# Expert loop: ScalarE keeps a copy of the per-row metadata, VectorE steps reordered, early pick sums split across pairs

A Trainium2 kernel in raw Bass, reviewed for correctness before it was run.

## The reference

~~~python
import numpy as np
import jax
import jax.numpy as jnp
def _softmax(x, axis=-1):
    return jax.nn.softmax(x, axis=axis)
def _gelu(x):
    return jax.nn.gelu(x, approximate=True)
def _silu(x):
    return jax.nn.silu(x)
def _sigmoid(x):
    return jax.nn.sigmoid(x)
def _layernorm(x, axis=-1, eps=1e-05):
    m = jnp.mean(x, axis=axis, keepdims=True)
    v = jnp.var(x, axis=axis, keepdims=True)
    return (x - m) / jnp.sqrt(v + eps)
def _scatter_add(tgt, idx, src, axis=0):
    return tgt.at[idx].add(src)
def _segment_sum(src, seg, n):
    return jax.ops.segment_sum(src, seg, n)
kernel_name = 'mk_seq_postln_d1_jaxref_r4_1978d0'
def setup_inputs(seed: int=0):
    np.random.seed(seed)
    _w = jnp.asarray
    def _L0_attn_setup():
        import jax, jax.numpy as jnp
        import numpy as np
        import math
        B, S, DM, H = (4, 1024, 256, 16)
        HD = DM // H
        key = jax.random.key(seed)
        ks = jax.random.split(key, 5)
        def xavier(k, shape):
            bound = math.sqrt(6.0 / (shape[0] + shape[1]))
            return jax.random.uniform(k, shape, jnp.float32, -bound, bound)
        return {'x': jax.random.normal(ks[0], (B, S, DM), jnp.float32), 'Wq': xavier(ks[1], (DM, DM)), 'Wk': xavier(ks[2], (DM, DM)), 'Wv': xavier(ks[3], (DM, DM)), 'Wfc': xavier(ks[4], (DM, DM))}
    _L0_attn_in = _L0_attn_setup()
    def _L0_ffn_setup():
        import jax, jax.numpy as jnp
        import numpy as np
        from jax import lax
        B, S, H = (2, 256, 256)
        I = 128
        E = 32
        TOP_K = 4
        N_GROUP = 4
        TOPK_GROUP = 2
        SCALE = 2.5
        N_SHARED = 2
        SH_I = I * N_SHARED
        def _route(tokens, router_weight, router_bias):
            logits = tokens.astype(jnp.float32) @ router_weight.astype(jnp.float32).T
            scores = jax.nn.sigmoid(logits)
            sfc = scores + router_bias[None, :]
            T = tokens.shape[0]
            grp = sfc.reshape(T, N_GROUP, E // N_GROUP)
            group_scores = lax.top_k(grp, 2)[0].sum(-1)
            _, gidx = lax.top_k(group_scores, TOPK_GROUP)
            gmask = jax.nn.one_hot(gidx, N_GROUP, dtype=sfc.dtype).sum(1)
            smask = jnp.broadcast_to(gmask[:, :, None], (T, N_GROUP, E // N_GROUP)).reshape(T, E)
            tmp = jnp.where(smask > 0, sfc, 0.0)
            _, topk_idx = lax.top_k(tmp, TOP_K)
            topk_w = jnp.take_along_axis(scores, topk_idx, axis=1)
            topk_w = topk_w / (topk_w.sum(-1, keepdims=True) + 1e-20)
            topk_w = topk_w * SCALE
            return (topk_idx, topk_w)
        key = jax.random.key(seed)
        ks = jax.random.split(key, 10)
        std = 0.02
        return {'hidden_states': jax.random.normal(ks[0], (B, S, H), jnp.float32), 'router_weight': jax.random.normal(ks[1], (E, H), jnp.float32) * std, 'router_bias': jnp.zeros((E,), jnp.float32), 'gate_w': jax.random.normal(ks[2], (E, I, H), jnp.float32) * std, 'up_w': jax.random.normal(ks[3], (E, I, H), jnp.float32) * std, 'down_w': jax.random.normal(ks[4], (E, H, I), jnp.float32) * std, 'shared_gate_w': jax.random.normal(ks[5], (SH_I, H), jnp.float32) * std, 'shared_up_w': jax.random.normal(ks[6], (SH_I, H), jnp.float32) * std, 'shared_down_w': jax.random.normal(ks[7], (H, SH_I), jnp.float32) * std}
    _L0_ffn_in = _L0_ffn_setup()
    _d = {'L0_attn_x': _L0_attn_in['x'], 'L0_attn_Wq': _L0_attn_in['Wq'], 'L0_attn_Wk': _L0_attn_in['Wk'], 'L0_attn_Wv': _L0_attn_in['Wv'], 'L0_attn_Wfc': _L0_attn_in['Wfc'], 'L0_ffn_router_weight': _L0_ffn_in['router_weight'], 'L0_ffn_router_bias': _L0_ffn_in['router_bias'], 'L0_ffn_gate_w': _L0_ffn_in['gate_w'], 'L0_ffn_up_w': _L0_ffn_in['up_w'], 'L0_ffn_down_w': _L0_ffn_in['down_w'], 'L0_ffn_shared_gate_w': _L0_ffn_in['shared_gate_w'], 'L0_ffn_shared_up_w': _L0_ffn_in['shared_up_w'], 'L0_ffn_shared_down_w': _L0_ffn_in['shared_down_w']}
    _x0 = _d['L0_attn_x']
    _d['L0_attn_x'] = jax.random.normal(jax.random.fold_in(jax.random.key(seed), 1), (4, 1024, 256), dtype=_x0.dtype)
    del _x0
    return _d
def reference(L0_attn_x, L0_attn_Wq, L0_attn_Wk, L0_attn_Wv, L0_attn_Wfc, L0_ffn_router_weight, L0_ffn_router_bias, L0_ffn_gate_w, L0_ffn_up_w, L0_ffn_down_w, L0_ffn_shared_gate_w, L0_ffn_shared_up_w, L0_ffn_shared_down_w):
    def _L0_attn_ref(x, Wq, Wk, Wv, Wfc):
        import jax, jax.numpy as jnp
        import numpy as np
        import math
        B, S, DM, H = (4, 1024, 256, 16)
        HD = DM // H
        b, s, dm = x.shape
        h, hd = (H, dm // H)
        Q = (x @ Wq.T).reshape(b, s, h, hd)
        K = (x @ Wk.T).reshape(b, s, h, hd)
        V = (x @ Wv.T).reshape(b, s, h, hd)
        scores = jnp.einsum('bshd,bstd->bsht', Q, K) / math.sqrt(hd)
        attn = jax.nn.softmax(scores, axis=-1)
        out = jnp.einsum('bsht,bstd->bshd', attn, V).reshape(b, s, dm)
        return out @ Wfc.T
    def _L0_ffn_ref(hidden_states, router_weight, router_bias, gate_w, up_w, down_w, shared_gate_w, shared_up_w, shared_down_w):
        import jax, jax.numpy as jnp
        import numpy as np
        from jax import lax
        B, S, H = (2, 256, 256)
        I = 128
        E = 32
        TOP_K = 4
        N_GROUP = 4
        TOPK_GROUP = 2
        SCALE = 2.5
        N_SHARED = 2
        SH_I = I * N_SHARED
        def _route(tokens, router_weight, router_bias):
            logits = tokens.astype(jnp.float32) @ router_weight.astype(jnp.float32).T
            scores = jax.nn.sigmoid(logits)
            sfc = scores + router_bias[None, :]
            T = tokens.shape[0]
            grp = sfc.reshape(T, N_GROUP, E // N_GROUP)
            group_scores = lax.top_k(grp, 2)[0].sum(-1)
            _, gidx = lax.top_k(group_scores, TOPK_GROUP)
            gmask = jax.nn.one_hot(gidx, N_GROUP, dtype=sfc.dtype).sum(1)
            smask = jnp.broadcast_to(gmask[:, :, None], (T, N_GROUP, E // N_GROUP)).reshape(T, E)
            tmp = jnp.where(smask > 0, sfc, 0.0)
            _, topk_idx = lax.top_k(tmp, TOP_K)
            topk_w = jnp.take_along_axis(scores, topk_idx, axis=1)
            topk_w = topk_w / (topk_w.sum(-1, keepdims=True) + 1e-20)
            topk_w = topk_w * SCALE
            return (topk_idx, topk_w)
        tokens = hidden_states.reshape(-1, H)
        topk_idx, topk_w = _route(tokens, router_weight, router_bias)
        gate_vals = jax.nn.silu(jnp.einsum('th,eih->tei', tokens, gate_w))
        up_vals = jnp.einsum('th,eih->tei', tokens, up_w)
        hidden_vals = gate_vals * up_vals
        expert_out = jnp.einsum('tei,ehi->teh', hidden_vals, down_w)
        sel = jnp.take_along_axis(expert_out, topk_idx[:, :, None], axis=1)
        mixed = (sel * topk_w[:, :, None].astype(sel.dtype)).sum(1)
        mixed = mixed.reshape(hidden_states.shape)
        sg = jax.nn.silu(jnp.einsum('bsh,ih->bsi', hidden_states, shared_gate_w))
        su = jnp.einsum('bsh,ih->bsi', hidden_states, shared_up_w)
        shared = jnp.einsum('bsi,hi->bsh', sg * su, shared_down_w)
        return mixed + shared
    x = L0_attn_x
    x = _layernorm(x + _L0_attn_ref(x, L0_attn_Wq, L0_attn_Wk, L0_attn_Wv, L0_attn_Wfc), axis=-1)
    x = _layernorm(x + _L0_ffn_ref(x, L0_ffn_router_weight, L0_ffn_router_bias, L0_ffn_gate_w, L0_ffn_up_w, L0_ffn_down_w, L0_ffn_shared_gate_w, L0_ffn_shared_up_w, L0_ffn_shared_down_w), axis=-1)
    return x
_drawn_inputs = setup_inputs
def setup_inputs(seed=0):
    import zlib
    import numpy as np
    out = dict(_drawn_inputs(seed))
    spreads = {'L0_ffn_router_bias': (0.0, 0.51)}
    factors = {'L0_ffn_router_weight': 4.564,
     'L0_ffn_gate_w': 3.824,
     'L0_ffn_up_w': 3.778,
     'L0_ffn_down_w': 3.778,
     'L0_ffn_shared_gate_w': 3.405,
     'L0_ffn_shared_up_w': 3.363,
     'L0_ffn_shared_down_w': 3.368}
    for name, (base, spread) in spreads.items():
        noise = np.random.default_rng([zlib.crc32(name.encode()), seed]).standard_normal(out[name].shape)
        drawn = base * np.exp(spread * noise) if base else spread * noise
        out[name] = jnp.asarray(drawn.astype(out[name].dtype))
    for name, factor in factors.items():
        out[name] = (out[name] * factor).astype(out[name].dtype)
    return out
~~~

## The kernel before

This version passed the check below.

Parts that the change does not touch are left out, as marked.

~~~python
from contextlib import ExitStack
import concourse.bass as bass
from concourse import mybir
F32 = mybir.dt.float32
BF16 = mybir.dt.bfloat16
U32 = mybir.dt.uint32
I32 = mybir.dt.int32
ALU = mybir.AluOpType
ACT = mybir.ActivationFunctionType
AX = mybir.AxisListType.X
P = 128
NTOK, DM = 4096, 256
NT = NTOK // P
KC = DM // P
NH = 16
HD = DM // NH
NE, EI = 32, 128
TOPK, NGROUP = 4, 4
GSZ = NE // NGROUP
SHI = 256
SCALE = 2.5
EPS = 1e-5
CT = 512
CH = NTOK // CT
TPC = CT // P
SLOT = 8
GRP = CT // SLOT
QB, KB = 2, 4
HALF = 2
SUP = GRP // 4 // HALF
FIRST_CHUNKS = 4
FIRST_TILES = FIRST_CHUNKS * TPC
CLASSES = FIRST_CHUNKS + 2
VE = CLASSES * NE
GATE_BANKS = ((6, 7), (0, 1))
VALUE_BANKS = OUT_BANKS = (4, 5)
LOGITS_BANK = 3
COUNT_BANKS = (4, 4, 4, 7, 4, 4, 4, 5)
DOWN_BANKS = ((5, 4), (5, 4), (5, 4), (5, 4), (5, 4))
X1T = 4
DOWN_AT_ONCE = 5
SUM_BANKS = {4: 6, 5: 0, 6: 2, 7: 4}
ROW = DM + 8
ID, WT = DM, DM + 1
QUAD = 4
MAXTILES = NTOK * TOPK // P + NE - 1
EBITS = 5
assert NE == 1 << EBITS
SLOTS = 2 * P
PADS = SLOTS + SLOTS // QUAD
REGION = NTOK + P
XROWS = NE * REGION + P + QUAD * P
PAD_PARTS = 4
assert CH == 8
NOWHERE = 1 << 18
# ... lines 56 to 59 left out
SUM_LAG = 3
SUM_GROUPS = FIRST_TILES
SUM_START = SUM_GROUPS + 1
for _t in range(FIRST_TILES):
    assert SUM_START - _t + SUM_LAG <= groups_behind(_t // TPC)
LATE_GROUPS = groups_behind(FIRST_CHUNKS)
COUNTED_FROM = SUM_START + SUM_LAG + 2
assert LATE_GROUPS == 4 and NTOK * TOPK // P // QUAD > COUNTED_FROM
def chunk(n):
    return 0 <= n < CH
def build(nc, xT, x, wqkv, wfc, wr, rbias, wsgu, wsd, wgu, wd, out):
    xs = nc.dram_tensor("expert_rows", [XROWS, ROW], F32).ap()
    z = nc.dram_tensor("pick_rows", [TOPK * NTOK, DM], F32).ap()
    q_slots = nc.dram_tensor("q_slots", [CH, SLOT, DM, GRP], F32).ap()
    k_slots = nc.dram_tensor("k_slots", [CH, SLOT, DM, GRP], F32).ap()
    v_slots = nc.dram_tensor("v_slots", [CH, SLOT, DM, GRP], F32).ap()
    o_slots = nc.dram_tensor("o_slots", [CH, SLOT, DM, GRP], F32).ap()
    with ExitStack() as ctx:
        def sb(name, shape, dt=F32):
            return ctx.enter_context(nc.sbuf_tensor(name, shape, dt))
        def bank(name):
            return ctx.enter_context(nc.psum_tensor(name, [P, 512], F32))
        def sem(name):
            return ctx.enter_context(nc.semaphore(name))
# ... lines 84 to 120 left out
        PT = over(wgu_sb, 14336, HALF, 512)
        O_sb = over(wgu_sb, 15360, HD * GRP)
        xT_sb = [over(wd_sb, i * 1024, KC, CT) for i in range(2)]
        QT = over(wd_sb, 2048, KC, CT)
        KT = over(wd_sb, 3072, KC, CT)
        VT = over(wd_sb, 4096, KC, CT)
        OT = [over(wd_sb, 5120 + i * 1024, KC, CT) for i in range(2)]
        WD_EARLY, GU_EARLY = 5120 // DM, 6144 // (KC * 2 * EI)
# ... lines 129 to 131 left out
        WD_LAST = 7168 // DM
# ... lines 133 to 178 left out
        region_e = sb("region_e", [P, NE])
        behind_u = over(prod, 0, VE).bitcast(U32)
        whole_u = over(prod, VE, VE).bitcast(U32)
        whole = over(prod, 2 * VE, VE + NE)
        ends = over(prod, 3 * VE + NE, NE)
        first_row = over(prod, 3 * VE + 2 * NE, VE + NE)
        lens = over(prod, 4 * VE + 3 * NE, VE)
        tend = over(prod, 5 * VE + 3 * NE, VE)
        past = over(prod, 6 * VE + 3 * NE, 2, VE)
        pend = over(prod, 8 * VE + 3 * NE, 2, VE)
        assert 10 * VE + 3 * NE <= 2048
        jump = over(wfc_sb.rearrange("p k c -> p (k c)"), 0, VE)
        ones_v = over(wfc_sb.rearrange("p k c -> p (k c)"), VE, VE)
        slot_e = sb("slot_e", [P, 2])
        slot_u = sb("slot_u", [P, 2], U32)
        slot_m = sb("slot_m", [P, 2], U32)
        slot_first = sb("slot_first", [P, 2])
        slot_base = sb("slot_base", [P, 2])
        slot_row = sb("slot_row", [P, 4])
        tab = sb("tab", [1, PADS + 8], I32)
        pack = [sb(f"pack{i}", [1, SLOTS // QUAD]) for i in range(2)]
        packed = sb("packed", [1, SLOTS // QUAD], U32)
        before = sb("before", [1, SLOTS // QUAD], U32)
        quadf = sb("quadf", [P, 1], U32)
        ids_last = sb("ids_last", [P, 2], U32)
        ids = [sb(f"ids{i}", [P, 2], U32) for i in range(2)]
        meta = [sb(f"meta{i}", [P, 2, 2]) for i in range(2)]
        xtT = [over(prod, i * 2 * DM, 2 * KC * P) for i in range(2)]
        y_sb = [over(prod, (4 + 2 * i) * DM, 2, DM) for i in range(2)]
        xt = [over(prod, 8 * DM + i * 2 * ROW, 2, ROW) for i in range(2)]
        y_last = over(prod, 8 * DM, 2, DM)
        cth = [over(prod, 8 * DM + 4 * ROW + i * 2 * P, 2 * P) for i in range(2)]
        hT = [over(prod, 8 * DM + 4 * ROW + (4 + 2 * i) * P, 2 * P) for i in range(2)]
        ws = [over(prod, 8 * DM + 4 * ROW + 8 * P + i * 2 * KC * 2 * EI, 2, KC * 2 * EI) for i in range(2)]
        early_z = wsgu_sb.rearrange("p k c -> p (k c)")
        early_sum = wqkv_sb.rearrange("p k c -> p (k c)")[:, 2 * CT:2 * CT + 2 * DM]
        zt = {g: over(wgu_sb, (g - 5) * TPC * TOPK * DM, TPC * TOPK, DM).rearrange("p (t k) c -> p t k c", k=TOPK)
              for g in range(FIRST_CHUNKS + 1, CH)}
        zt[FIRST_CHUNKS] = over(stage.rearrange("p t k r -> p (t k r)"), 0, TPC * TOPK, DM)\
            .rearrange("p (t k) c -> p t k c", k=TOPK)
        banks = [bank(f"bank{i}") for i in range(8)]
        tr_ps = banks[4]
        SEMS = """xT_loaded0 xT_loaded1 x_loaded0 x_loaded1 qkv_w small_w big_w consts pads cast zeros bits masks
        q_wr k_wr v_wr o_wr q_rd k_rd v_rd o_rd
        proj_ready evac s_ready smax qk_shift exp_ready p_sum p_rec p_norm pT ptx_ready o_ready o_copied
        y_ready res_ready st mvs veps_ready rstd_ready nmean_ready x1_ready
        x1T_ps x1T_copied logits_ready eneg_ready gu_ready th_ready gth_ready hs_ready sd_ready sx_ready
        route onehot_ready idw_ready staged rank_ready rk pos_ready scat0 scat1 scat2 scat3
        b tabT tab_ready
        xt0 xt1 cX_ps cX_copied cmeta ws_ready ids_ready cgu_ps cth_ready ch_ready cy_ps cy_copied
        yscat0 yscat1
        e_free e_z e_half e_sum
        d_a d_ps dst_ready dmv_ready dveps_ready drstd_ready dnm_ready o2_ready stored""".split()
        S = {name: sem(name) for name in SEMS}
        xT_loaded = [S["xT_loaded0"], S["xT_loaded1"]]
        x_loaded = [S["x_loaded0"], S["x_loaded1"]]
        scattered = [S[f"scat{i}"] for i in range(TPC)]
        xt_loaded = [S["xt0"], S["xt1"]]
        y_scattered = [S["yscat0"], S["yscat1"]]
        z_loaded = {g: [sem(f"z_loaded{g}_{t}") for t in range(TPC)] for g in range(FIRST_CHUNKS, CH)}
        NSMALL = 5 * 16
        NCONST = 13
        NBIG = 6
        QUADS = PADS
        block = ctx.enter_context(nc.Block())
        def sum_of(g, t):
            return banks[SUM_BANKS[g] + t // 2][:, (t % 2) * DM:(t % 2 + 1) * DM]
        def wait_apart(eng, semaphore, value):
            goal = value if isinstance(value, int) else eng.snap(eng.to_reg(value))
            eng.wait_ge(S["consts"], NCONST)
            eng.wait_ge(semaphore, goal)
        def n_quads(eng):
            eng.wait_ge(S["tab_ready"], 1)
            return eng.value_load(tab[0:1, QUADS:QUADS + 1], min_val=NTOK * TOPK // P // QUAD - COUNTED_FROM,
                                  max_val=(MAXTILES + QUAD - 1) // QUAD - COUNTED_FROM) + COUNTED_FROM
        def quad_experts(eng, quad):
            return eng.value_load(tab[0:1, bass.ds(quad + SLOTS, 1)], min_val=0, max_val=NE ** (QUAD + 2) - 1)
# ... lines 256 to 260 left out
        def _(sp):
# ... lines 262 to 289 left out
            def read_q(n):
# ... lines 291 to 294 left out
                for half in range(QB):
                    sp.dma_start(Q2[half * 64:(half + 1) * 64, half * 1024:(half + 1) * 1024],
                                 rows[half * 64:(half + 1) * 64, :]).then_inc(S["q_rd"], 16)
            def read_k(n, pairs):
                sp.wait_ge(S["k_wr"], 32 * (n + 1))
                if n:
                    sp.wait_ge(S["s_ready"], 2 * n)
                rows = k_slots[n].rearrange("t (d h) g -> (t d) (h g)", d=HD)
                for pair in pairs:
                    for t in range(2 * pair, 2 * pair + 2):
                        sp.dma_start(K2[t * HD:(t + 1) * HD, (t % KB) * 1024:(t % KB + 1) * 1024],
# ... lines 306 to 447 left out
            sp.wait_ge(S["pads"], 16 * (QUAD + PAD_PARTS))
            def load_rows(pair, par, first):
                rows = [sp.value_load(tab[0:1, bass.ds(pair * QUAD + 2 * par + j, 1)], min_val=0, max_val=XROWS - P)
                        for j in range(2)]
                if not first:
                    sp.wait_ge(S["cX_ps"], 2 * pair + par - 1)
                    sp.wait_ge(S["cmeta"], 2 * pair + par - 1)
                for j in range(2):
                    sp.dma_start(xt[par][:, j, :], xs[bass.ds(rows[j], P), :]).then_inc(xt_loaded[par], 16)
# ... lines 457 to 466 left out
            for par in range(2):
                sp.wait_ge(y_scattered[par], quads * 32 - 32 * LATE_GROUPS)
            load_picks(FIRST_CHUNKS)
            for par in range(2):
                sp.wait_ge(y_scattered[par], quads * 32)
            for g in range(FIRST_CHUNKS + 1, CH):
                load_picks(g)
        @block.gpsimd
        def _(pool):
# ... lines 476 to 482 left out
            pool.iota(iota_e[:, :], [[1, NE]], base=0, channel_multiplier=0,
                      allow_small_or_imprecise_dtypes=True).then_inc(S["consts"], 1)
            pool.iota(slot_col[:, :], [[P, 2]], base=0, channel_multiplier=1,
                      allow_small_or_imprecise_dtypes=True).then_inc(S["consts"], 1)
            pool.iota(outid[:, :, :], [[P * TOPK, TPC], [1, TOPK]], base=0, channel_multiplier=TOPK,
                      allow_small_or_imprecise_dtypes=True).then_inc(S["consts"], 1)
            pool.iota(lower[:, :], [[1, NGROUP], [-1, NGROUP]], base=0, channel_multiplier=0,
                      allow_small_or_imprecise_dtypes=True).then_inc(S["bits"], 1)
            pool.iota(part_u[:, :], [[0, 1]], base=0, channel_multiplier=1).then_inc(S["bits"], 1)
            pool.wait_ge(S["consts"], 8)
# ... lines 493 to 496 left out
            pool.iota(pad_rows[:, ID:ID + 1], [[0, 1]], base=NOWHERE, channel_multiplier=1,
                      allow_small_or_imprecise_dtypes=True).then_inc(S["consts"], 1)
            pool.memset(ranks_sb[:, TPC, :], float(P)).then_inc(S["consts"], 1)
            pool.iota(region_e[:, :], [[REGION, NE]], base=0, channel_multiplier=0,
                      allow_small_or_imprecise_dtypes=True).then_inc(S["consts"], 1)
            assert NCONST == 13
            def invert(b):
                pool.wait_ge(S["veps_ready"], b + 1)
                pool.tensor_tensor(rstdt[:, :], vepst[:, :], neg_half[:, :], ALU.pow).then_inc(S["rstd_ready"], 1)
            def scatter_rows(e, first, last):
                pool.wait_ge(S["pos_ready"], e + 1)
                for n in range(first, last):
                    i, k = n // TOPK, n % TOPK
                    pool.wait_ge(S["staged"], TPC * e + i + 1)
                    pool.indirect_dma_start(
                        xs, bass.IndirectOffsetOnAxis(ap=pos[e % 2][:, i, k:k + 1], axis=0),
                        stage[:, i, k, :], None, bounds_check=XROWS - 1,
                        oob_is_err=False).then_inc(scattered[i], 16)
            invert(0)
            invert(1)
# ... lines 517 to 537 left out
            def scatter_y(pair, par, index, rows):
                wait_apart(pool, S["ids_ready"], pair * 2 + par + 1)
                wait_apart(pool, S["cy_copied"], pair * 2 + par + 1)
                for j in range(2):
                    pool.indirect_dma_start(
                        z, bass.IndirectOffsetOnAxis(ap=index[:, j:j + 1], axis=0),
                        rows[:, j, :], None, bounds_check=TOPK * NTOK - 1,
                        oob_is_err=False).then_inc(y_scattered[par], 16)
            with pool.Fori(0, quads - 1) as quad:
                scatter_y(quad, 0, ids[0], y_sb[0])
                scatter_y(quad, 1, ids[1], y_sb[1])
            scatter_y(quads - 1, 0, ids[0], y_sb[0])
            scatter_y(quads - 1, 1, ids_last, y_last)
            def invert_sums(g, step, first, last):
                pool.wait_ge(S["dveps_ready"], step + 1)
                pool.tensor_tensor(drstd[g][:, first:last], dveps[g][:, first:last], neg_half[:, first:last],
# ... lines 554 to 557 left out
            invert_sums(CH - 1, CH, 2, TPC)
        def quads_with_ends(eng, quads, body, beside=None):
            body(0, 0, False, True)
            body(0, 1, True, True)
# ... lines 562 to 574 left out
        def _(act):
# ... lines 576 to 583 left out
            def stage_rows(e, tiles):
                act.wait_ge(S["x1_ready"], TPC * (e + 1))
                act.wait_ge(S["idw_ready"], 2 * e + 2)
                for i in tiles:
                    if e:
                        act.wait_ge(scattered[i], 16 * TOPK * e)
                    act.activation(stage[:, i, :, 0:DM],
                                   x1_of(e)[:, i, :].unsqueeze(1).broadcast_to([P, TOPK, DM]), ACT.Copy)
                    act.activation(stage[:, i, :, ID:ID + 2], idw[:, i, :, :], ACT.Copy).then_inc(S["staged"], 1)
            def evacuate(a, j):
                act.wait_ge(S["proj_ready"], 6 * a + j + 1)
# ... lines 595 to 599 left out
                else:
                    act.activation(VT[:, j - 4, :].rearrange("p (s q g) -> p s q g", s=SLOT, q=4),
                                   banks[j % 2][:, :].rearrange("p (q s g) -> p s q g", s=SLOT, q=4),
                                   ACT.Copy).then_inc(S["evac"], 1)
            def copy_o(p, hf):
                act.wait_ge(S["o_ready"], 2 * p + hf + 1)
# ... lines 606 to 611 left out
            def turned(b, k):
                act.wait_ge(S["x1T_ps"], KC * b + k + 1)
                if b >= X1T:
                    act.wait_ge(S["gu_ready"], 2 * (b - X1T + 1))
                act.activation(x1T_sb[b % X1T][:, k, :], banks[2 + k][:, :], ACT.Copy).then_inc(S["x1T_copied"], 1)
            def normalise(b):
                act.wait_ge(S["rstd_ready"], b + 1)
                act.wait_ge(S["nmean_ready"], b + 1)
                for i in range(TPC):
                    act.activation(x1_of(b)[:, i, :], res[:, i, :], ACT.Identity, bias=nmeant[:, i:i + 1],
                                   scale=rstdt[:, i:i + 1]).then_inc(S["x1_ready"], 1)
            def copy_ranks(e):
                act.wait_ge(S["rank_ready"], e + 1)
                if e:
                    act.wait_ge(S["rk"], RK * e)
                act.activation(ranks_sb[:, :, :],
                               banks[COUNT_BANKS[e]][:, 0:(TPC + 1) * NE].rearrange("p (i e) -> p i e", e=NE),
                               ACT.Copy).then_inc(S["rk"], 1)
            def sigmoid_parts(b):
                act.wait_ge(S["logits_ready"], b + 1)
# ... lines 632 to 643 left out
            def expand(p, hf):
# ... lines 645 to 647 left out
                for t2 in range(QB):
                    act.activation(PTx[:, hf, :, t2 * NH:(t2 + 1) * NH],
                                   PT[:, hf, :].rearrange("p (i m) -> p i m", m=NH),
                                   ACT.Copy, scale=t2_mask[:, t2:t2 + 1]).then_inc(S["ptx_ready"], 1)
            act.wait_ge(S["masks"], 4)
            evacuate(0, 0)
# ... lines 654 to 813 left out
            turned(7, 1)
            tanh_of(3, 0)
            stage_rows(6, range(2, 3))
            tanh_of(3, 1)
            sigmoid_parts(7)
            stage_rows(6, range(3, 4))
            tanh_of(4, 0)
            tanh_of(4, 1)
            copy_ranks(7)
            stage_rows(7, range(0, 2))
            tanh_of(5, 0)
            stage_rows(7, range(2, 3))
            tanh_of(5, 1)
            stage_rows(7, range(3, 4))
            tanh_of(6, 0)
            tanh_of(6, 1)
            tanh_of(7, 0)
            tanh_of(7, 1)
            act.activation(silu_first[:, :], neg_half[:, 0:1], ACT.Silu)
            quads = n_quads(act)
            def copy_xT(n, par):
                act.wait_ge(S["cX_ps"], n + 1)
                if not (isinstance(n, int) and n < 2):
                    act.wait_ge(S["cgu_ps"], n - 1)
                act.activation(xtT[par][:, :], banks[2][:, :], ACT.Copy).then_inc(S["cX_copied"], 1)
            def copy_y(n, par, old, final=False):
                act.wait_ge(S["cy_ps"], n + 1)
                act.wait_ge(S["cmeta"], n + 1)
                if old is not None:
                    act.wait_ge(y_scattered[par], old)
                to = y_last if final else y_sb[par]
                for j in range(2):
                    last = act.activation(to[:, j, :], banks[6 + par][:, j * DM:(j + 1) * DM], ACT.Copy,
                                          scale=meta[par][:, j, 1:2])
                last.then_inc(S["cy_copied"], 1)
            def pairs(quad, par, has_prev, has_next):
                n = quad * 2 + par
                if has_next:
                    copy_xT(n + 1, 1 - par)
                act.wait_ge(S["cgu_ps"], n + 1)
                act.activation(cth[par][:, :], banks[par][:, 0:2 * P], ACT.Silu)\
                    .then_inc(S["cth_ready"], 1)
                if has_prev:
                    first = isinstance(n, int) and n < 3
                    copy_y(n - 1, 1 - par, None if first else (quad * 32 if par else quad * 32 - 32))
            def load_early(quad, tile, par):
                if par:
                    return
                act.wait_ge(S["e_free"], tile + 1)
                for i in range(2):
                    act.wait_ge(y_scattered[i], quad * 32 - 32 * SUM_LAG)
                act.dma_start(early_z[:, :], z.rearrange("(n k) c -> n (k c)", k=TOPK)[bass.ds(tile * P, P), :])\
                    .then_inc(S["e_z"], 16)
            copy_xT(0, 0)
            quads_with_ends(act, quads, pairs, load_early)
            act.wait_ge(S["cX_ps"], quads * 2 - 1)
            copy_y(quads * 2 - 1, 1, None, True)
            def finish(g, step, first, last):
                act.wait_ge(S["dnm_ready"], step + 1)
                for t in range(first, last):
                    at = (g * TPC + t) * DM
                    row = sx[:, at:at + DM] if g < FIRST_CHUNKS else sum_of(g, t)
                    done = act.activation(sx[:, at:at + DM], row, ACT.Identity, bias=dnm[g][:, t:t + 1],
                                          scale=drstd[g][:, t:t + 1])
                done.then_inc(S["o2_ready"], 1)
                act.wait_ge(S["o2_ready"], step + 1)
                at = g * CT
                act.dma_start(out[at + first * P:at + last * P, :].rearrange("(t p) c -> p t c", p=P),
                              x1_of(g)[:, first:last, :]).then_inc(S["stored"], 16)
            for g in range(CH - 1):
                finish(g, g, 0, TPC)
# ... lines 885 to 888 left out
        def _(pe):
# ... lines 890 to 958 left out
            def count_picks(e):
# ... lines 960 to 963 left out
                pe.matmul(ranks, ident[:, :],
                          ranks_sb[:, TPC, :].unsqueeze(1).broadcast_to([P, TPC + 1, NE]), start=True, stop=False)
                for i in range(TPC):
                    for k in range(TOPK):
                        pe.matmul(ranks[:, i, :], before_b[:, :], onehot[:, i, k, :], start=False, stop=False)
                for i in range(TPC):
                    n = TPC - i
                    for k in range(TOPK):
                        last = pe.matmul(ranks[:, i + 1:, :], ones_b[:, :],
                                         onehot[:, i, k, :].unsqueeze(1).broadcast_to([P, n, NE]),
                                         start=False, stop=(i == TPC - 1 and k == TOPK - 1))
                last.then_inc(S["rank_ready"], 1)
            project(0, 0)
# ... lines 977 to 1230 left out
            def transposes(n, par, quad):
                pe.wait_ge(xt_loaded[par], quad * 32 + 32)
                if not (isinstance(n, int) and n < 1):
                    pe.wait_ge(S["cX_copied"], n)
                for j in range(2):
                    for k in range(KC):
                        c = (j * KC + k) * P
                        last = pe.transpose(banks[2][:, c:c + P], xt[par][:, j, k * P:(k + 1) * P], ident[:, :])
                last.then_inc(S["cX_ps"], 1)
            word = [None]
            def pairs(quad, par, has_prev, has_next):
                n = quad * 2 + par
                if has_next:
                    transposes(n + 1, 1 - par, quad if par == 0 else quad + 1)
                pe.wait_ge(S["cX_copied"], n + 1)
                pe.wait_ge(S["ws_ready"], n + 1)
                if not (isinstance(n, int) and n < 2):
                    pe.wait_ge(S["ch_ready"], n - 1)
                for j in range(2):
                    for u in range(2):
                        for k in range(KC):
                            c = (j * KC + k) * P
                            w = (2 * k + u) * EI
                            last = mm(banks[par][:, (2 * u + j) * P:(2 * u + j + 1) * P],
                                      ws[par][:, j, w:w + EI], xtT[par][:, c:c + P], k, KC)
                last.then_inc(S["cgu_ps"], 1)
                if par == 0:
                    word[0] = quad_experts(pe, quad)
                if has_prev:
                    down(n - 1, 1 - par, 0 if par else QUAD)
            def down(n, par, slot):
                pe.wait_ge(S["ch_ready"], n + 1)
                if not (isinstance(n, int) and n < 2):
                    pe.wait_ge(S["cy_copied"], n - 1)
                for j in range(2):
                    last = mm(banks[6 + par][:, j * DM:(j + 1) * DM], hT[par][:, j * P:(j + 1) * P],
                              wd_sb[:, bass.ds(expert(word[0], slot + j) * DM, DM)], 0, 1)
                last.then_inc(S["cy_ps"], 1)
            transposes(0, 0, 0)
            quads_with_ends(pe, quads, pairs)
# ... lines 1271 to 1286 left out
            sum_down(5)
            pe.wait_ge(S["cy_copied"], quads * 2)
            sum_rows(4)
            sum_down(6)
# ... lines 1291 to 1295 left out
        def _(dve):
            dve.memset(K2, 0.0).then_inc(S["zeros"], 1)
            dve.memset(stage[:, :, :, WT + 1:ROW], 0.0).then_inc(S["cast"], 1)
            dve.wait_ge(S["bits"], 2)
            dve.tensor_scalar(lower[:, :], lower[:, :], 0.0, None, ALU.is_gt).then_inc(S["masks"], 1)
            dve.tensor_scalar(bit_u[:, :], part_u[:, :], 4, 1, ALU.logical_shift_right, ALU.bitwise_and)\
                .then_inc(S["masks"], 1)
# ... lines 1303 to 1318 left out
            def moments_of(b):
# ... lines 1320 to 1326 left out
                dve.wait_ge(S["mvs"], TPC * (b + 1))
                dve.tensor_scalar(vepst[:, :], mvt[:, :, 1], EPS, None, ALU.add).then_inc(S["veps_ready"], 1)
            def negate_mean(b):
                dve.wait_ge(S["rstd_ready"], b + 1)
# ... lines 1331 to 1592 left out
            def classes(tensor, n):
                return tensor.rearrange("p (c e) -> p c e", c=n)
            at(dve.tensor_scalar(behind_u[:, 0:NE], total, -1.0, None, ALU.add))
            at(dve.tensor_tensor(classes(behind_u[:, NE:], CLASSES - 1),
                                 total.unsqueeze(1).broadcast_to([P, CLASSES - 1, NE]), cums[:, :, :], ALU.subtract))
# ... lines 1598 to 1600 left out
            after()
            at(dve.tensor_scalar(whole_u[:, :], behind_u[:, :], 7, None, ALU.logical_shift_right))
            after()
            at(dve.tensor_copy(whole[:, 0:VE], whole_u[:, :]))
# ... lines 1605 to 1617 left out
            for c in range(2):
                at(dve.tensor_scalar(past[:, c, :], tend[:, :], slot_col[:, c:c + 1], None, ALU.is_le))
            after()
            at(dve.tensor_reduce(slot_e[:, :], past[:, :, :], AX, ALU.add))
            at(dve.tensor_tensor(pend[:, :, :], past[:, :, :],
                                 jump[:, :].unsqueeze(1).broadcast_to([P, 2, VE]), ALU.mult))
            after()
            at(dve.tensor_scalar(slot_u[:, :], slot_e[:, :], 0.0, None, ALU.add))
            at(dve.tensor_reduce(slot_first[:, :], pend[:, :, :], AX, ALU.add))
            after()
            at(dve.tensor_scalar(slot_m[:, :], slot_u[:, :], NE - 1, None, ALU.bitwise_and))
            at(dve.tensor_tensor(slot_row[:, 0:2], slot_base[:, :], slot_first[:, :], ALU.add))
            after()
# ... lines 1631 to 1637 left out
            at(dve.tensor_copy(pack[0][:, :], experts[:, :, QUAD - 1]))
            at(dve.tensor_scalar(quadf[:, :], tend[:, VE - 1:VE], float(QUAD - 1 - COUNTED_FROM * QUAD), None, ALU.add))
            after()
            at(dve.tensor_scalar(tab[0:1, QUADS:QUADS + 1].bitcast(U32), quadf[0:1, :], 2, None,
                                 ALU.logical_shift_right))
            for j in (2, 1, 0):
                after()
                to = packed[:, :] if j == 0 else pack[(j + 1) % 2][:, :]
                at(dve.scalar_tensor_tensor(out=to, in0=pack[j % 2][:, :], scalar=float(NE),
                                            in1=experts[:, :, j], op0=ALU.mult, op1=ALU.add))
            after()
            tab_u = tab[0:1, :].bitcast(U32)
            at(dve.tensor_scalar(before[:, 1:], packed[:, 0:SLOTS // QUAD - 1], 2 * EBITS, QUAD * EBITS,
                                 ALU.logical_shift_right, ALU.logical_shift_left))
            at(dve.tensor_copy(tab_u[:, SLOTS:SLOTS + 1], packed[:, 0:1]))
            after()
            at(dve.tensor_tensor(tab_u[:, SLOTS + 1:PADS], before[:, 1:], packed[:, 1:], ALU.bitwise_or))
            after()
            dve.memset(quadf[:, :], 0.0).then_inc(S["tab_ready"], 1)
            add_shared(4, 0)
            add_shared(4, 1)
            gated(6, 0)
            gated(6, 1)
            gated(7, 0)
            gated(7, 1)
            quads = n_quads(dve)
            def copy_meta(n, par, quad):
                dve.wait_ge(xt_loaded[par], quad * 32 + 32)
                if not (isinstance(n, int) and n < 2):
                    dve.wait_ge(S["ids_ready"], n - 1)
                    dve.wait_ge(S["cy_copied"], n - 1)
                dve.tensor_copy(meta[par][:, :, :], xt[par][:, :, ID:ID + 2]).then_inc(S["cmeta"], 1)
            def find_weights(quad, slot):
                word = quad_experts(dve, quad)
                return [dve.snap(dve.to_reg(expert(word, slot + j) * (KC * 2 * EI)), min_val=0,
                                 max_val=(NE - 1) * KC * 2 * EI) for j in range(2)]
            def copy_weights(par, found):
                for j in range(2):
                    last = dve.tensor_copy(ws[par][:, j, :], wgu_sb[:, bass.ds(found[j], KC * 2 * EI)])
                last.then_inc(S["ws_ready"], 1)
            def label_rows(n, par, old, final=False):
                dve.wait_ge(S["cmeta"], n + 1)
                if old is not None:
                    dve.wait_ge(y_scattered[par], old)
                to = ids_last if final else ids[par]
                dve.tensor_copy(to[:, :], meta[par][:, :, 0]).then_inc(S["ids_ready"], 1)
            def pairs(quad, par, has_prev, has_next, more=True):
                n = quad * 2 + par
                if more:
                    found = find_weights(quad + 1, 2 * par)
                dve.wait_ge(S["cth_ready"], n + 1)
                if not (isinstance(n, int) and n < 2):
                    dve.wait_ge(S["cy_ps"], n - 1)
                dve.tensor_tensor(hT[par][:, :], cth[par][:, :], banks[par][:, 2 * P:4 * P], ALU.mult)\
                    .then_inc(S["ch_ready"], 1)
                if more:
                    dve.wait_ge(S["cgu_ps"], n + 1)
                    copy_weights(par, found)
                if has_prev:
                    first = isinstance(n, int) and n < 3
                    label_rows(n - 1, 1 - par, None if first else (quad * 32 if par else quad * 32 - 32))
                if has_next:
                    copy_meta(n + 1, 1 - par, quad + par)
            def sum_early(tile):
                dve.wait_ge(S["e_z"], tile * 16 + 16)
                dve.tensor_tensor(early_sum[:, :], early_z[:, 0:2 * DM], early_z[:, 2 * DM:], ALU.add)\
                    .then_inc(S["e_free"], 1)
                dve.wait_ge(S["e_free"], tile + 2)
                dve.tensor_tensor(early_sum[:, 0:DM], early_sum[:, 0:DM], early_sum[:, DM:], ALU.add)\
                    .then_inc(S["e_half"], 1)
                dve.wait_ge(S["e_half"], tile + 1)
                dve.tensor_tensor(sx[:, bass.ds(tile * DM, DM)], sx[:, bass.ds(tile * DM, DM)], early_sum[:, 0:DM],
                                  ALU.add).then_inc(S["e_sum"], 1)
            dve.memset(slot_first[:, :], 0.0).then_inc(S["e_free"], 1)
            copy_meta(0, 0, 0)
            dve.wait_ge(S["big_w"], 16 * NBIG)
            copy_weights(0, find_weights(0, 0))
            copy_weights(1, find_weights(0, 2))
            pairs(0, 0, False, True)
            pairs(0, 1, True, True)
            with dve.Fori(1, quads - SUM_START) as quad:
                pairs(quad, 0, True, True)
                pairs(quad, 1, True, True)
            with dve.Fori(0, SUM_GROUPS) as tile:
                quad = dve.snap(dve.to_reg(quads - SUM_START + tile))
                pairs(quad, 0, True, True)
                pairs(quad, 1, True, True)
                sum_early(tile)
            pairs(quads - 1, 0, True, True, False)
            pairs(quads - 1, 1, True, False, False)
            label_rows(quads * 2 - 1, 1, None, True)
            def add_picks(g, tiles):
                for t in tiles:
                    dve.wait_ge(z_loaded[g][t], 16)
                    dve.tensor_tensor(zt[g][:, t, 0:2, :], zt[g][:, t, 0:2, :], zt[g][:, t, 2:4, :], ALU.add)\
                        .then_inc(S["d_a"], 1)
            def scale_mean(g, step, first, last):
                dve.wait_ge(S["drstd_ready"], step + 1)
                dve.scalar_tensor_tensor(out=dnm[g][:, first:last], in0=dmv[g][:, first:last, 0], scalar=-1.0,
                                         in1=drstd[g][:, first:last], op0=ALU.mult, op1=ALU.mult)\
                    .then_inc(S["dnm_ready"], 1)
            def moments(g, first, last):
                for t in range(first, last):
                    if g < FIRST_CHUNKS:
                        at = (g * TPC + t) * DM
                        row = sx[:, at:at + DM]
                    else:
                        dve.wait_ge(S["d_ps"], TPC * (g - FIRST_CHUNKS) + 2 * (t // 2) + 2)
                        row = sum_of(g, t)
                    dve.bn_stats(dstats[g][:, t, :], row).then_inc(S["dst_ready"], 1)
                for t in range(first, last):
                    dve.wait_ge(S["dst_ready"], TPC * g + t + 1)
                    dve.bn_aggr(dmv[g][:, t, :], dstats[g][:, t, :]).then_inc(S["dmv_ready"], 1)
                dve.wait_ge(S["dmv_ready"], TPC * g + last)
                dve.tensor_scalar(dveps[g][:, first:last], dmv[g][:, first:last, 1], EPS, None, ALU.add)\
                    .then_inc(S["dveps_ready"], 1)
            dve.wait_ge(S["e_sum"], FIRST_TILES)
            moments(0, 0, TPC)
            moments(1, 0, TPC)
# ... lines 1757 to 1779 left out
ROUTE = 39
RK = 3
BSTEPS = 22
def kernel(L0_attn_x, L0_attn_Wq, L0_attn_Wk, L0_attn_Wv, L0_attn_Wfc, L0_ffn_router_weight,
           L0_ffn_router_bias, L0_ffn_gate_w, L0_ffn_up_w, L0_ffn_down_w, L0_ffn_shared_gate_w,
           L0_ffn_shared_up_w, L0_ffn_shared_down_w):
    import numpy as np
    import concourse.bacc as bacc
    from concourse.bass_utils import run_bass_kernel_spmd
    def arr(a):
# ... lines 1790 to 1798 left out
    ins = {
# ... lines 1800 to 1803 left out
        "wr": chunked(L0_ffn_router_weight),
        "rbias": np.broadcast_to(arr(L0_ffn_router_bias)[None, :], (P, NE)),
        "wsgu": chunked(np.concatenate([arr(L0_ffn_shared_gate_w), arr(L0_ffn_shared_up_w)], axis=0)),
        "wsd": chunked(L0_ffn_shared_down_w),
        "wgu": np.concatenate([gate, up], axis=1).transpose(3, 0, 2, 1).reshape(P, -1),
        "wd": arr(L0_ffn_down_w).transpose(2, 0, 1).reshape(P, -1),
    }
    nc = bacc.Bacc("TRN2", target_bir_lowering=False, num_devices=1)
    arrays, args = {}, []
    for name, a in ins.items():
        a = np.ascontiguousarray(a)
        arrays[f"in_{name}"] = a
        args.append(nc.dram_tensor(f"in_{name}", a.shape, mybir.dt.from_np(a.dtype), kind="ExternalInput").ap())
    args.append(nc.dram_tensor("out_0", (NTOK, DM), F32, kind="ExternalOutput").ap())
# ... lines 1818 to 1821 left out
~~~

## The change

The expert loop should stop holding VectorE's metadata copy behind ScalarE's late output copy. ScalarE now copies `meta` into a second pair of tiles, `kept`, and both the output scaling and the index labels read from there. `copy_meta` can therefore run at the top of each pair. The early pick sum is split into `sum_halves` and `sum_row`, placed in adjacent pairs before the weight copy, so its latency is spread over the loop.

~~~diff
--- before.py
+++ after.py
@@ -202,8 +202,9 @@
         quadf = sb("quadf", [P, 1], U32)
         ids_last = sb("ids_last", [P, 2], U32)
         ids = [sb(f"ids{i}", [P, 2], U32) for i in range(2)]
         meta = [sb(f"meta{i}", [P, 2, 2]) for i in range(2)]
+        kept = [sb(f"kept{i}", [P, 2, 2]) for i in range(2)]
         xtT = [over(prod, i * 2 * DM, 2 * KC * P) for i in range(2)]
         y_sb = [over(prod, (4 + 2 * i) * DM, 2, DM) for i in range(2)]
         xt = [over(prod, 8 * DM + i * 2 * ROW, 2, ROW) for i in range(2)]
         y_last = over(prod, 8 * DM, 2, DM)
@@ -224,9 +225,9 @@
         y_ready res_ready st mvs veps_ready rstd_ready nmean_ready x1_ready
         x1T_ps x1T_copied logits_ready eneg_ready gu_ready th_ready gth_ready hs_ready sd_ready sx_ready
         route onehot_ready idw_ready staged rank_ready rk pos_ready scat0 scat1 scat2 scat3
         b tabT tab_ready
-        xt0 xt1 cX_ps cX_copied cmeta ws_ready ids_ready cgu_ps cth_ready ch_ready cy_ps cy_copied
+        xt0 xt1 cX_ps cX_copied cmeta kept ws_ready ids_ready cgu_ps cth_ready ch_ready cy_ps cy_copied
         yscat0 yscat1
         e_free e_z e_half e_sum
         d_a d_ps dst_ready dmv_ready dveps_ready drstd_ready dnm_ready o2_ready stored""".split()
         S = {name: sem(name) for name in SEMS}
@@ -837,18 +838,24 @@
                     act.wait_ge(S["cgu_ps"], n - 1)
                 act.activation(xtT[par][:, :], banks[2][:, :], ACT.Copy).then_inc(S["cX_copied"], 1)
             def copy_y(n, par, old, final=False):
                 act.wait_ge(S["cy_ps"], n + 1)
-                act.wait_ge(S["cmeta"], n + 1)
+                act.wait_ge(S["kept"], n + 1)
                 if old is not None:
                     act.wait_ge(y_scattered[par], old)
                 to = y_last if final else y_sb[par]
                 for j in range(2):
                     last = act.activation(to[:, j, :], banks[6 + par][:, j * DM:(j + 1) * DM], ACT.Copy,
-                                          scale=meta[par][:, j, 1:2])
+                                          scale=kept[par][:, j, 1:2])
                 last.then_inc(S["cy_copied"], 1)
+            def keep_meta(n, par):
+                act.wait_ge(S["cmeta"], n + 1)
+                if not (isinstance(n, int) and n < 2):
+                    act.wait_ge(S["ids_ready"], n - 1)
+                act.activation(kept[par][:, :, :], meta[par][:, :, :], ACT.Copy).then_inc(S["kept"], 1)
             def pairs(quad, par, has_prev, has_next):
                 n = quad * 2 + par
+                keep_meta(n, par)
                 if has_next:
                     copy_xT(n + 1, 1 - par)
                 act.wait_ge(S["cgu_ps"], n + 1)
                 act.activation(cth[par][:, :], banks[par][:, 0:2 * P], ACT.Silu)\
@@ -1663,10 +1670,9 @@
             quads = n_quads(dve)
             def copy_meta(n, par, quad):
                 dve.wait_ge(xt_loaded[par], quad * 32 + 32)
                 if not (isinstance(n, int) and n < 2):
-                    dve.wait_ge(S["ids_ready"], n - 1)
-                    dve.wait_ge(S["cy_copied"], n - 1)
+                    dve.wait_ge(S["kept"], n - 1)
                 dve.tensor_copy(meta[par][:, :, :], xt[par][:, :, ID:ID + 2]).then_inc(S["cmeta"], 1)
             def find_weights(quad, slot):
                 word = quad_experts(dve, quad)
                 return [dve.snap(dve.to_reg(expert(word, slot + j) * (KC * 2 * EI)), min_val=0,
@@ -1675,34 +1681,38 @@
                 for j in range(2):
                     last = dve.tensor_copy(ws[par][:, j, :], wgu_sb[:, bass.ds(found[j], KC * 2 * EI)])
                 last.then_inc(S["ws_ready"], 1)
             def label_rows(n, par, old, final=False):
-                dve.wait_ge(S["cmeta"], n + 1)
+                dve.wait_ge(S["kept"], n + 1)
                 if old is not None:
                     dve.wait_ge(y_scattered[par], old)
                 to = ids_last if final else ids[par]
-                dve.tensor_copy(to[:, :], meta[par][:, :, 0]).then_inc(S["ids_ready"], 1)
-            def pairs(quad, par, has_prev, has_next, more=True):
+                dve.tensor_copy(to[:, :], kept[par][:, :, 0]).then_inc(S["ids_ready"], 1)
+            def pairs(quad, par, has_prev, has_next, more=True, beside=None):
                 n = quad * 2 + par
-                if more:
-                    found = find_weights(quad + 1, 2 * par)
+                if has_next:
+                    copy_meta(n + 1, 1 - par, quad + par)
                 dve.wait_ge(S["cth_ready"], n + 1)
                 if not (isinstance(n, int) and n < 2):
                     dve.wait_ge(S["cy_ps"], n - 1)
                 dve.tensor_tensor(hT[par][:, :], cth[par][:, :], banks[par][:, 2 * P:4 * P], ALU.mult)\
                     .then_inc(S["ch_ready"], 1)
-                if more:
-                    dve.wait_ge(S["cgu_ps"], n + 1)
-                    copy_weights(par, found)
                 if has_prev:
                     first = isinstance(n, int) and n < 3
                     label_rows(n - 1, 1 - par, None if first else (quad * 32 if par else quad * 32 - 32))
-                if has_next:
-                    copy_meta(n + 1, 1 - par, quad + par)
-            def sum_early(tile):
+                if beside:
+                    beside()
+                if more:
+                    found = find_weights(quad + 1, 2 * par)
+                    dve.wait_ge(S["cgu_ps"], n + 1)
+                    copy_weights(par, found)
+            def sum_halves(tile):
                 dve.wait_ge(S["e_z"], tile * 16 + 16)
+                if not isinstance(tile, int):
+                    dve.wait_ge(S["e_sum"], tile)
                 dve.tensor_tensor(early_sum[:, :], early_z[:, 0:2 * DM], early_z[:, 2 * DM:], ALU.add)\
                     .then_inc(S["e_free"], 1)
+            def sum_row(tile):
                 dve.wait_ge(S["e_free"], tile + 2)
                 dve.tensor_tensor(early_sum[:, 0:DM], early_sum[:, 0:DM], early_sum[:, DM:], ALU.add)\
                     .then_inc(S["e_half"], 1)
                 dve.wait_ge(S["e_half"], tile + 1)
@@ -1717,14 +1727,16 @@
             pairs(0, 1, True, True)
             with dve.Fori(1, quads - SUM_START) as quad:
                 pairs(quad, 0, True, True)
                 pairs(quad, 1, True, True)
-            with dve.Fori(0, SUM_GROUPS) as tile:
+            first = dve.snap(dve.to_reg(quads - SUM_START))
+            pairs(first, 0, True, True)
+            pairs(first, 1, True, True, beside=lambda: sum_halves(0))
+            with dve.Fori(1, SUM_GROUPS) as tile:
                 quad = dve.snap(dve.to_reg(quads - SUM_START + tile))
-                pairs(quad, 0, True, True)
-                pairs(quad, 1, True, True)
-                sum_early(tile)
-            pairs(quads - 1, 0, True, True, False)
+                pairs(quad, 0, True, True, beside=lambda: sum_row(tile - 1))
+                pairs(quad, 1, True, True, beside=lambda: sum_halves(tile))
+            pairs(quads - 1, 0, True, True, False, lambda: sum_row(SUM_GROUPS - 1))
             pairs(quads - 1, 1, True, False, False)
             label_rows(quads * 2 - 1, 1, None, True)
             def add_picks(g, tiles):
                 for t in tiles:
~~~

## The check

The check is the build for the chip, then a run in the instruction-level simulator with its race detector on. The run must end, and the outputs must be finite and agree with the reference within bounds. The ways it can end:

A. it passes
B. a data race: two accesses to the same memory (SBUF, PSUM or DRAM) that nothing orders, a PSUM bank conflict among them
C. a semaphore race: a wait that different increments can meet, or an increment or clear that is not ordered with a wait and can change what the wait sees
D. deadlock or hang: instructions wait on each other for ever, whether the build finds the cycle, the simulator stops, or the run times out
E. NaN or inf turns up in an output or on the way
F. wrong values: finite, but they differ from the reference by more than the check allows
G. a read of memory that was never written or still holds another tile's data, or an access out of bounds
H. the build refuses the kernel: no space, an operand or instruction that the hardware rules do not allow, or a check of the builder such as low-precision accumulation
I. the chip stops the program with an error

## The review, before the run

Notation: n = 2·quad + par, and each tile pair is reused every two n.

**`meta[par]`.** VectorE writes it in `copy_meta(n)` and ScalarE reads it in `keep_meta(n)` after `act.wait_ge(S["cmeta"], n + 1)`. The overwrite waits for `kept >= n - 1`, which means `keep_meta(n-2)` has finished. Safe.

**`kept[par]`, write to read.** `copy_y(n)` and `label_rows(n)` both wait for `kept >= n + 1`. Safe, including ScalarE waiting on its own write.

**`kept[par]`, read to overwrite.** There are two readers.
- `label_rows(n-2)` on VectorE is covered by `act.wait_ge(S["ids_ready"], n - 1)`.
- `copy_y(n-2)` on ScalarE reads `scale=kept[par][:, j, 1:2]` and signals `cy_copied` = n-1. `keep_meta(n)` never waits for that.

ScalarE's order is Silu(n-1), `copy_y(n-2)`, perhaps `load_early`, then `keep_meta(n)`. The read and the overwrite are therefore neighbours from n = 2 on.

No indirect path closes this gap.
- `cmeta >= n + 1` comes from `copy_meta(n)`, at the top of VectorE's pair n-1.
- `ids_ready >= n - 1` comes from `label_rows(n-2)`. That follows Silu(n-1), `kept >= n - 1`, `down(n-3)` through `cy_ps`, and the scatter of n-4, and none of these waits for `copy_y(n-2)`.
- The waits on `cy_copied` for n-2 sit in `scatter_y(n-2)` and `down(n)`, and neither feeds `keep_meta(n)`.

Only ScalarE's issue order remains. The Trainium skill's VectorE page warns that issue order does not secure a same-engine read after write. It does not settle this opposite direction.

The code itself treats that direction as needing a wait. The old `copy_meta` waited on VectorE's own `ids_ready` before overwriting `meta`. The new `sum_halves` waits on `e_sum`, which only protects `sum_row`'s last read of `early_sum`, because the previous write was already awaited through `e_half`. The old cross-engine `cy_copied` wait was dropped with no replacement on ScalarE. This place deserves the least trust.

**`early_sum`, `early_z`.**
- `sum_halves(t)` raises `e_free` to t+2, and `sum_row(t)` waits for t+2.
- `sum_halves(t)` waits for `e_sum >= t`.
- `load_early(t)` waits for `e_free >= t + 1`.
- Tiles 0 to 15 each get one `sum_halves` and one `sum_row`, the last being `sum_row(SUM_GROUPS - 1)`. `e_sum` ends at 16 = `FIRST_TILES`. Safe.

**Deadlock.**
- `keep_meta(n)` needs VectorE's pair n-1 as far as `label_rows(n-2)`, which needs Silu(n-1), earlier on ScalarE.
- `copy_meta(n+1)` needs `keep_meta(n-1)`.
- `sum_halves(t)` needs a load issued after ScalarE's (quad, 0), and that load needs `sum_halves(t-1)` from the quad before.
- No cycle appears. The first pairs skip the waits through the `n < 2` tests.

**`ws`, `hT`, PSUM.** `copy_weights` keeps its `cgu_ps >= n + 1` wait, and two initial copies plus one per pair match `ws_ready >= n + 1`. `hT` still waits for `cth_ready` and `cy_ps`, so bank order is unchanged.

**`y_last` over `xt[0]`.** The last `keep_meta` waited for `cmeta >= 2 * quads`, and the `cX_ps` wait remains. Safe.

**Trip counts.** The peeled group `first` plus `Fori(1, SUM_GROUPS)` covers the same 16 quads. `(tile - 1) * DM` starts at 0.

**Numerics and shapes.** `kept` is fp32 [P, 2, 2]. Indices reach about 2^18 and are exact in fp32, and those of the real rows already went through an `ACT.Copy` into `stage`. `kept[par][:, :, 0]` has the shape of `ids`.

**Resources.** The change adds 32 bytes per partition, one semaphore and a few registers. SBUF is heavily overlaid, so a small build risk remains.

Chances: A 34%, B 56%, C 2%, D 2%, E 0.5%, F 1%, G 1%, H 3%, I 0.5%.

Forecast: B

## The result

The version failed with a data race.

~~~text
RaceCondition: Single-core race (core 0)
WRITE(kept0) without proper synchronization with prior op READ(kept0) which is Activation instruction #269, but this WRITE is only synchronized with Activation instructions through #268.
Prior Instruction I-1900 : ACT Activation wait:S[kept]>=1 out=[dt.float32@prod_set+1024:[[6400, 128], [1, 256]]] in=[dt.float32@bank6_set:[[512, 128], [1, 256]], 0, dt.float32@kept0_set+1:[[4, 128], [1, 1]], 0] func=ActivationFunctionType.Copy 
Current Instruction I-1915 : ACT Activation wait:S[ids_ready]>=R[Activation_tmp_1912] out=[dt.float32@kept0_set:[[4, 128], [1, 4]]] in=[dt.float32@meta0_set:[[4, 128], [1, 4]], 0, 1, 0] func=ActivationFunctionType.Copy  update:S[kept]++1
~~~

## The repair

A later version passed the same check. Against the failing version:

~~~diff
--- before.py
+++ after.py
@@ -845,18 +845,19 @@
                 to = y_last if final else y_sb[par]
                 for j in range(2):
                     last = act.activation(to[:, j, :], banks[6 + par][:, j * DM:(j + 1) * DM], ACT.Copy,
                                           scale=kept[par][:, j, 1:2])
                 last.then_inc(S["cy_copied"], 1)
             def keep_meta(n, par):
                 act.wait_ge(S["cmeta"], n + 1)
                 if not (isinstance(n, int) and n < 2):
                     act.wait_ge(S["ids_ready"], n - 1)
+                    act.wait_ge(S["cy_copied"], n - 1)
                 act.activation(kept[par][:, :, :], meta[par][:, :, :], ACT.Copy).then_inc(S["kept"], 1)
             def pairs(quad, par, has_prev, has_next):
                 n = quad * 2 + par
                 keep_meta(n, par)
                 if has_next:
                     copy_xT(n + 1, 1 - par)
                 act.wait_ge(S["cgu_ps"], n + 1)
                 act.activation(cth[par][:, :], banks[par][:, 0:2 * P], ACT.Silu)\
                     .then_inc(S["cth_ready"], 1)
~~~

## Why

**Fault.** Two ScalarE steps touch `kept[par]` with no semaphore between them. `copy_y(n-2)` reads it through `scale=kept[par][:, j, 1:2]`, and `keep_meta(n)` overwrites it. The overwrite waits for two things:

- `act.wait_ge(S["cmeta"], n + 1)`, which says the new `meta` is there.
- `act.wait_ge(S["ids_ready"], n - 1)`, which says `label_rows(n-2)`, the VectorE reader, is done.

Neither says that `copy_y(n-2)` is done. Its signal is `last.then_inc(S["cy_copied"], 1)`, which the failing `keep_meta` never waits for. Before the change the writer was VectorE's `copy_meta`, which waited for both `ids_ready` and `cy_copied`. The change moved the guarded copy to ScalarE and carried over only the first wait.

**The message.** The prior instruction waits `S[kept]>=1`, so n + 1 = 1 and n = 0. It reads `bank6_set` and `kept0_set+1`, and writes `prod_set+1024`. Those are `banks[6]`, `kept[0][:, 0, 1:2]` and `y_sb[0]` (4 · 256 = 1024). So it is the j = 0 half of `copy_y(0, 0, None)`, called from pair (0, 1).

The current instruction writes all four elements of `kept0` after a wait on `ids_ready` against a register, so it is a `keep_meta` with a run-time n. The next even n after 0 is n = 2. Its wait value is n - 1 = 1.

ScalarE's order there is: `keep_meta(1)`, `copy_xT(2)`, Silu(1), `copy_y(0)` for j = 0 and j = 1, then `keep_meta(2)`. `ids_ready` = 1 comes from `label_rows(0)` in VectorE's pair (0, 1), after that pair's `dve.wait_ge(S["cth_ready"], n + 1)`. That wait orders it behind Silu(1), the instruction directly before the j = 0 read. The tool's pair of numbers, read #269 and order known only through #268, fits this exactly if #268 is that Silu.

**Repair.** The one added line, `act.wait_ge(S["cy_copied"], n - 1)`, supplies the missing edge. `copy_y` increments `cy_copied` once per n, on its j = 1 activation, so `copy_y(n-2)` brings it to n - 1. For n = 2 the wait is for 1, the increment of `copy_y(0)`. For n = 0 and 1 there is no earlier reader, and the `n < 2` test skips the wait.

This is a cure. The write now waits for a completion signal from the reader, and the rule is the same for both parities. It cannot deadlock by itself, since `copy_y(n-2)` stands before `keep_meta(n)` on the same engine. The `ids_ready` wait stays necessary for the VectorE reader. The repair contains no other line.

The purpose of the change survives in the code. `copy_meta(n)` now depends on `keep_meta(n-2)`, and through it on `copy_y(n-4)` rather than `copy_y(n-2)`.

**Not settled.** The message does not name instruction #268, and ScalarE's loop around these pairs is not fully printed. The cost of the added wait was not run.

## On a chip

The evidence shown does not settle this. The Trainium skill's ScalarE page says back-to-back ACTIVATEs overlap by about 93 ns and its VectorE page reports a same-engine read after write seen stale, but neither measures a write that follows a read of the same [P, 1] scale operand. If the write did overtake the read, output rows would be scaled by another row's routing weight.

## The review in hindsight

The review was right about both place and kind. The deciding step was to list the two readers of `kept[par]` separately and ask which wait of `keep_meta(n)` covers each. `label_rows(n-2)` was covered by `ids_ready`; for `copy_y(n-2)` it noted that "`keep_meta(n)` never waits for that."

It then closed the indirect routes. It traced `ids_ready >= n - 1` back through `label_rows(n-2)` and found that it reaches only as far as Silu(n-1). That is the boundary the tool's #268 and #269 fit.

It also took the code's own habit as evidence that same-engine order is not enough: the old `copy_meta` waited on VectorE's own `ids_ready`, and the new `sum_halves` waits on `e_sum`. That made a race more likely than a pass, though 34% still went to A because the skill page covers only the read-after-write direction. The run settles that the checker objects to the other direction too.

Its remaining lines, on `early_sum`, trip counts and deadlock, are consistent with the passing repair, which changes none of that code except for the wait added to `keep_meta`.

## What to carry to other kernels

When a copy that guards a buffer moves to another engine, list every reader of the new buffer and match each to a wait of the next overwrite. A reader on the writer's own engine counts too: the race detector here refused a ScalarE write close behind a ScalarE read with no semaphore between them. When a wait is deleted from the old writer, ask which reader it stood for and whether that reader still exists. Follow a remaining wait back to the last instruction it covers; here it stopped one instruction before the read that the tool named.
